# A change to a kernel

A Trainium2 kernel in raw Bass. Each change is traced through the code before it is run; then its result is given, and at the end why.

## The inputs

From the reference program:

~~~python
kernel_name = 'mk_sandwich_d1_jaxref_r8_5503b9'
~~~

The reference program's inputs, by name, type and shape:

~~~text
L0_attn_inputs: float32 [1, 2048, 512]
L0_attn_conv_w: float32 [3, 512, 384]
L0_attn_conv_b: float32 [384]
L0_attn_wq: float32 [128, 16, 64]
L0_attn_bq: float32 [16, 64]
L0_attn_wk: float32 [128, 16, 64]
L0_attn_bk: float32 [16, 64]
L0_attn_wv: float32 [128, 16, 64]
L0_attn_bv: float32 [16, 64]
L0_attn_wo: float32 [16, 64, 128]
L0_attn_bo: float32 [128]
L0_attn_proj_w: float32 [128, 512]
L0_attn_proj_b: float32 [512]
L0_ffn_W: float32 [512, 512]
L0_ffn_b: float32 [512]
L0_ffn_A: float32 [8, 16, 512]
L0_ffn_B: float32 [8, 512, 16]
L0_ffn_router_W: float32 [8, 512]
L0_ffn_router_b: float32 [8]
~~~

## The kernel

This version passes the check below. Parts that the changes do not touch are left out, as marked.

~~~python
from contextlib import ExitStack
import concourse.bass as bass
from concourse import mybir
F32 = mybir.dt.float32
F32R = mybir.dt.float32r
BF16 = mybir.dt.bfloat16
ALU = mybir.AluOpType
ACT = mybir.ActivationFunctionType
AX_X = mybir.AxisListType.X
P = 128
EPS = 1e-5
MASKED = -1e9
# ... lines 13 to 20 left out
):
    _, L, D = x.shape
    C, H, E = wq.shape
    TAPS = conv_w.shape[0]
    NE, R = lora_a.shape[:2]
    KT = D // P
    NBLK = L // P
    GB = 4
    GT = GB * P
    NG = NBLK // GB
    NP = H // 2
    NK = TAPS * KT
# ... lines 33 to 39 left out
    with ExitStack() as ctx:
        def sb(name, shape, dt=F32, scope=ctx):
            return scope.enter_context(nc.sbuf_tensor(name, shape, dt))
        def bank(name):
            return ctx.enter_context(nc.psum_tensor(name, [P, 512], F32))
        def sem(name):
            return ctx.enter_context(nc.semaphore(name))
        x1 = sb("x1", [P, NBLK, D])
# ... lines 48 to 57 stand in the diff
        acc = sb("acc", [P, D])
        ones = sb("ones", [P, P])
        ph1 = ExitStack()
        cw_hi = sb("cw_hi", [P, NK, 3 * C], F32R, ph1)
        cw_lo = sb("cw_lo", [P, NK, 3 * C], F32R, ph1)
# ... lines 63 to 89 left out
        wv_hi, wv_lo = sb("wv_hi", [P, H * E], F32R), sb("wv_lo", [P, H * E], F32R)
        wo_hi, wo_lo = sb("wo_hi", [P, NP, C], F32R), sb("wo_lo", [P, NP, C], F32R)
        pj_hi, pj_lo = sb("pj_hi", [P, D], F32R), sb("pj_lo", [P, D], F32R)
        NB = 3 * NP + 3 + 1
        bias_rows, biases, bq_sc = sb("bias_rows", [NB, P]), sb("biases", [P, NB]), sb("bq_sc", [P, NP])
        bk_sb, bv_sb = biases[:, NP:2 * NP], biases[:, 2 * NP:3 * NP]
        conv_bias, bo_sb = biases[:, 3 * NP:3 * NP + 3], biases[:, 3 * NP + 3:NB]
        pb_sb = sb("pb_sb", [P, D])
        ident16 = sb("ident16", [P, P], BF16)
        mask16 = sb("mask16", [P, 4 * P], BF16)
# ... lines 100 to 110 stand in the diff
        probs = sb("probs", [P, 2, 8, P])
        pT = sb("pT", [P, 8, P])
        ctx_hi, ctx_lo = sb("ctx_hi", [P, 2, GT], F32R), sb("ctx_lo", [P, 2, GT], F32R)
        o_hi, o_lo = sb("o_hi", [P, GT], F32R), sb("o_lo", [P, GT], F32R)
        S_BANK = [bank("scores0"), bank("scores1")]
        Q_BANK, K_BANK = bank("proj_q"), bank("proj_k")
# ... lines 117 to 124 stand in the diff
        out_done = [sem(f"out_done{i}") for i in range(GB)]
        pool_const, dve_const, bias_done = sem("pool_const"), sem("dve_const"), sem("bias_done")
        bias_full = sem("bias_full")
        w_hi_done, w_split = sem("w_hi_done"), sem("w_split")
        edge_zero, edge_step, edge_n, edge_full = sem("edge_zero"), sem("edge_step"), sem("edge_n"), sem("edge_full")
        edge_hi_done, edge_split = sem("edge_hi_done"), sem("edge_split")
        edge_var, edge_rstd = sem("edge_var"), sem("edge_rstd")
        ln1_raw, ln1_stats, ln1_var, ln1_rstd = sem("ln1_raw"), sem("ln1_stats"), sem("ln1_var"), sem("ln1_rstd")
# ... lines 133 to 140 stand in the diff
        pv_full, ctx_hi_done, ctx_split, o_used = sem("pv_full"), sem("ctx_hi_done"), sem("ctx_split"), sem("o_used")
        oacc_full, o_hi_done, o_split, pj_full, pj_evac = sem("oacc_full"), sem("o_hi_done"), sem("o_split"), sem("pj_full"), sem("pj_evac")
        lno_raw, lno_stats, lno_var, lno_rstd = sem("lno_raw"), sem("lno_stats"), sem("lno_var"), sem("lno_rstd")
        on_ready, x1_ready = sem("on_ready"), sem("x1_ready")
        ln2_raw, ln2_stats, ln2_var, ln2_rstd, ln2_kept = sem("ln2_raw"), sem("ln2_stats"), sem("ln2_var"), sem("ln2_rstd"), sem("ln2_kept")
        xm_ready, acc_done = sem("xm_ready"), sem("acc_done")
# ... lines 147 to 152 left out
        y_full, y_ready, y_raw, y_stats, y_var, y_rstd = sem("y_full"), sem("y_ready"), sem("y_raw"), sem("y_stats"), sem("y_var"), sem("y_rstd")
# ... lines 154 to 171 left out
        NW = len(splits)
        def landing(i):
# ... lines 174 to 179 stand in the diff
        block = ctx.enter_context(nc.Block())
# ... lines 181 to 214 left out
        def rsqrt_chain(pool, n, stats_sem, var_sem, done_sem, count, mv, ve, rs, half):
            pool.wait_ge(stats_sem, count)
            nc.gpsimd.tensor_tensor(ve, mv, eps_sb[0:ve.shape[0], 0:n], ALU.add).then_inc(var_sem, 1)
            pool.wait_ge(var_sem, count)
            nc.gpsimd.tensor_tensor(rs, ve, half, ALU.pow).then_inc(done_sem, 1)
        @block.gpsimd
        def _(pool):
            nc.gpsimd.memset(edge[:, :], 0.0).then_inc(edge_zero, 1)
            nc.gpsimd.memset(ident[:, :], 0.0).then_inc(pool_const, 1)
            nc.gpsimd.memset(neg_half[:, :], -0.5).then_inc(pool_const, 1)
            nc.gpsimd.memset(eps_sb[:, :], EPS).then_inc(pool_const, 1)
# ... lines 226 to 241 stand in the diff
                                    pattern=[[0, 4], [-1, P]], channel_multiplier=1).then_inc(pool_const, 1)
            nc.gpsimd.affine_select(out=rowmask[:, 0:1], in_=rowmask[:, 0:1], compare_op=ALU.is_ge, fill=0.0,
                                    base=-Q_START, pattern=[[0, 1]], channel_multiplier=1).then_inc(pool_const, 1)
            nc.gpsimd.affine_select(out=rowmask[:, NBLK - 1:NBLK], in_=rowmask[:, NBLK - 1:NBLK],
                                    compare_op=ALU.is_ge, fill=0.0, base=P - 1 + Q_END, pattern=[[0, 1]],
                                    channel_multiplier=-1).then_inc(pool_const, 1)
            def halo(g, at_edge):
                pool.wait_ge(edge_split, 1)
# ... lines 250 to 259 stand in the diff
                    for h in range(2):
                        pool.wait_ge(rinv_ready, 16 * g + (2 * p + h + 1))
                        part = probs[:, p % 2, 4 * h:4 * h + 4, :]
# ... lines 263 to 288 stand in the diff
            nc.gpsimd.affine_select(out=expert[:, :], in_=expert[:, :], compare_op=ALU.is_ge, fill=0.0, base=0,
# ... lines 290 to 293 left out
            with pool.Fori(0, NBLK // NY) as i:
# ... lines 295 to 303 stand in the diff
        @block.scalar
        def _(act):
            for n, src in enumerate((bq, bk, bv)):
                act.dma_start(bias_rows[n * NP:(n + 1) * NP, :], src.rearrange("(p two) e -> p (two e)", two=2)).then_inc(small_in, 16)
# ... lines 308 to 321 left out
            nc.scalar.activation(edge_hi[:, :, :], V_BANK[:, 0:KT * 2 * NG].rearrange("p (k t) -> p k t", k=KT),
                                 ACT.Copy).then_inc(edge_hi_done, 1)
            act.wait_ge(bias_full, 1)
            nc.scalar.activation(biases[:, :], S_BANK[0][:, 0:NB], ACT.Copy).then_inc(bias_done, 1)
            nc.scalar.activation(bq_sc[:, :], S_BANK[0][:, 0:NP], ACT.Copy, scale=SCALE).then_inc(bias_done, 1)
# ... lines 327 to 385 stand in the diff
            for k in range(KT):
                act.wait_ge(wT_full, k + 1)
                nc.scalar.activation(wT[:, k, :], T_BANK[k % 2][:, :], ACT.Copy).then_inc(wT_ready, 1)
# ... lines 389 to 406 left out
            with act.Fori(0, NBLK // 2) as i:
                n0 = 2 * i
                for s in range(2):
# ... lines 410 to 417 stand in the diff
                dve.wait_ge(raw, count)
            def x_block(n):
# ... lines 420 to 435 stand in the diff
                nc.vector.tensor_tensor(xt_lo[:, :, 1 + b * P:1 + (b + 1) * P], bk[:, :].rearrange("p (k t) -> p k t", k=KT),
                                        xt_hi[:, :, 1 + b * P:1 + (b + 1) * P].bitcast(F32), ALU.subtract).then_inc(xt_split, 1)
# ... lines 438 to 443 left out
            ln1_statistics(0)
            dve.wait_ge(edge_in, 16 * (2 * NG - 2))
# ... lines 446 to 458 stand in the diff
                                    edge_hi[:, :, :].bitcast(F32), ALU.subtract).then_inc(edge_split, 1)
            for i in range(GB, NW):
                split_lo(i)
# ... lines 462 to 479 stand in the diff
                                        op=ALU.max, axis=AX_X, negate=True).then_inc(nmax_ready, 1)
# ... lines 481 to 560 stand in the diff
            def stat(n, c):
                if type(n) is int:
                    return stats2[:, n, c:c + 1]
# ... lines 564 to 595 left out
            def y_statistics(n, s, n_done):
                dve.wait_ge(y_full, n + 1)
                if n_done is not None:
# ... lines 599 to 610 stand in the diff
                for s in range(NY):
# ... lines 612 to 626 left out
        def _(pe):
            def three(bank_ap, lhs_hi, lhs_lo, rhs_hi, rhs_lo, start, stop):
                nc.tensor.matmul(bank_ap, lhs_hi, rhs_hi, start=start, stop=False)
                nc.tensor.matmul(bank_ap, lhs_hi, rhs_lo, start=False, stop=False)
# ... lines 631 to 637 stand in the diff
                pe.wait_ge(xn_ready, b + 1)
                if b >= 2:
                    pe.wait_ge(xt_split, b - 1)
# ... lines 641 to 647 left out
            nc.tensor.transpose(S_BANK[0][:, 0:NB], bias_rows[:, :], ident[0:NB, 0:NB]).then_inc(bias_full, 1)
            pe.wait_ge(bias_done, 2)
# ... lines 650 to 678 stand in the diff
                    if h == 0 and p > 0:
                        pe.wait_ge(ptA_ready, 8 * g + p)
                    if h == 1 and p > 0:
                        pe.wait_ge(ptB_ready, 8 * g + p)
# ... lines 683 to 700 stand in the diff
                if p == 0 and not first:
                    pe.wait_ge(o_split, g)
# ... lines 703 to 753 stand in the diff
            group(NG - 1, False, True)
            pe.wait_ge(ffn_in, 16 * N_FFN)
            for k in range(KT):
                if k >= 2:
                    pe.wait_ge(wT_ready, k - 1)
                for t in range(KT):
                    last = nc.tensor.transpose(T_BANK[k % 2][:, t * P:(t + 1) * P], w_raw[:, t, k * P:(k + 1) * P], ident[:, :])
                last.then_inc(wT_full, 1)
# ... lines 762 to 767 stand in the diff
            pe.wait_ge(acc_done, NBLK)
            for k in range(KT):
                last = nc.tensor.matmul(O_BANK[:, k * P:(k + 1) * P], acc[:, k * P:(k + 1) * P], ones[:, :], start=True, stop=True)
# ... lines 771 to 829 left out
~~~

## The check

Each version is built for the chip and then run in the instruction-level simulator with its race detector on. The run must end, and the outputs must be finite and agree with the reference within bounds. A version can fail by a data race, a semaphore race, a deadlock, NaN or inf, wrong values, a read of memory that it has not written, or a refusal by the build. The simulator fills memory that was never written with NaN and refuses most reads of bytes that still belong to an earlier tile.

## Change 1, to the kernel above

~~~diff
--- before.py
+++ after.py
@@ -48,10 +48,12 @@
         rows = sb("rows", [P, GB, D])
         ident = sb("ident", [P, P])
         stats2 = sb("stats2", [P, NBLK, 2])
-        bn_raw = sb("bn_raw", [P, GB, 6])
-        bn_mv = sb("bn_mv", [P, GB, 2])
-        var_eps = sb("var_eps", [P, GB])
-        rstd = sb("rstd", [P, GB])
+        def norm_set(name):
+            return (sb(f"{name}_raw_sb", [P, GB, 6]), sb(f"{name}_mv", [P, GB, 2]), sb(f"{name}_ve", [P, GB]),
+                    sb(f"{name}_rs", [P, GB]))
+        raw_1, mv_1, ve_1, rs_1 = norm_set("in")
+        raw_o, mv_o, ve_o, rs_o = norm_set("attn")
+        raw_2, mv_2, ve_2, rs_2 = norm_set("mid")
         neg_half, eps_sb = sb("neg_half", [P, GB]), sb("eps_sb", [P, GB])
         rowmask = sb("rowmask", [P, NBLK])
         mrstd = sb("mrstd", [P, GB])
@@ -100,11 +102,11 @@
         edge = sb("edge", [2 * NG, D])
         edge_bn, edge_mv = sb("edge_bn", [2 * NG, 6]), sb("edge_mv", [2 * NG, 2])
         edge_hi, edge_lo = sb("edge_hi", [P, KT, 2 * NG], F32R), sb("edge_lo", [P, KT, 2 * NG], F32R)
+        xn = sb("xn", [P, 2, D])
         xt_hi, xt_lo = sb("xt_hi", [P, KT, GT + 2], F32R), sb("xt_lo", [P, KT, GT + 2], F32R)
         qkv_hi, qkv_lo = sb("qkv_hi", [P, 3, GT], F32R), sb("qkv_lo", [P, 3, GT], F32R)
         vh = sb("vh", [P, GB, H * E])
-        q_hi, q_lo = sb("q_hi", [P, GT], F32R), sb("q_lo", [P, GT], F32R)
-        k_hi, k_lo = sb("k_hi", [P, GB, 2, P], F32R), sb("k_lo", [P, GB, 2, P], F32R)
+        qT, kT = sb("qT", [P, 2, GT]), sb("kT", [P, 2, GT])
         nmax = sb("nmax", [P, 2, 8])
         rsum = sb("rsum", [P, 2, 8])
         rinv = sb("rinv", [P, 2, 8])
@@ -117,8 +119,9 @@
         T_BANK = [bank("trans0"), bank("trans1")]
         V_BANK = bank("context")
         O_BANK = bank("attn_out")
-        CONV_BANK = [T_BANK[0], T_BANK[1], V_BANK]
-        PJ_BANK = [Q_BANK, K_BANK]
+        CONV_BANK = [Q_BANK, K_BANK, V_BANK]
+        VH_BANK = [T_BANK[0], T_BANK[1], V_BANK]
+        PJ_BANK = S_BANK
         x_first, x_rest, edge_in, small_in = sem("x_first"), sem("x_rest"), sem("edge_in"), sem("small_in")
         w_in = [sem(f"w_in{i}") for i in range(4)]
         ffn_in = sem("ffn_in")
@@ -133,8 +136,7 @@
         xn_ready, xt_full, xt_hi_done, xt_split = sem("xn_ready"), sem("xt_full"), sem("xt_hi_done"), sem("xt_split")
         halo_done, conv_full, qkv_hi_done, qkv_split = sem("halo_done"), sem("conv_full"), sem("qkv_hi_done"), sem("qkv_split")
         v_full, vh_ready = sem("v_full"), sem("vh_ready")
-        q_full, k_full, q_hi_done, k_hi_done = sem("q_full"), sem("k_full"), sem("q_hi_done"), sem("k_hi_done")
-        q_split, k_split = sem("q_split"), sem("k_split")
+        q_full, k_full, q_ready, k_ready = sem("q_full"), sem("k_full"), sem("q_ready"), sem("k_ready")
         s_full, nmax_ready, exp_done, rinv_ready = sem("s_full"), sem("nmax_ready"), sem("exp_done"), sem("rinv_ready")
         pn_ready, t_full = sem("pn_ready"), sem("t_full")
         ptA_ready, ptB_ready = sem("ptA_ready"), sem("ptB_ready")
@@ -174,6 +176,7 @@
             return vh[:, i % 4, 0:splits[i][2]]
         CH = [2, 0, 1]
         X_SLOTS = [3, 4, 5, 6]
+        QK_AFTER = [1, 5]
         LORA_BANK = [T_BANK[0], T_BANK[1], V_BANK, S_BANK[1]]
         N_SMALL = 6
         N_FFN = KT + 5
@@ -226,16 +229,14 @@
             pool.wait_ge(pool_const, 3)
             nc.gpsimd.affine_select(out=ident[:, :], in_=ident[:, :], compare_op=ALU.not_equal, fill=1.0,
                                     base=0, pattern=[[-1, P]], channel_multiplier=1).then_inc(pool_const, 1)
-            rsqrt_chain(pool, GB, ln1_stats, ln1_var, ln1_rstd, 1, bn_mv[:, :, 1], var_eps[:, :], rstd[:, :], neg_half[:, :])
+            rsqrt_chain(pool, GB, ln1_stats, ln1_var, ln1_rstd, 1, mv_1[:, :, 1], ve_1[:, :], rs_1[:, :], neg_half[:, :])
             rsqrt_chain(pool, 1, edge_n, edge_var, edge_rstd, 1, edge_mv[:, 1:2], edge_bn[:, 0:1], edge_bn[:, 1:2],
                         neg_half[0:2 * NG, 0:1])
             pool.wait_ge(pool_const, 4)
             nc.gpsimd.tensor_copy(ident16[:, :], ident[:, :]).then_inc(pool_const, 1)
             nc.gpsimd.memset(mask16[:, :], 0.0).then_inc(pool_const, 1)
             nc.gpsimd.memset(rowmask[:, :], 1.0).then_inc(pool_const, 1)
-            nc.gpsimd.memset(acc[:, :], 0.0).then_inc(pool_const, 1)
-            nc.gpsimd.memset(ones[:, :], 1.0).then_inc(pool_const, 1)
-            pool.wait_ge(pool_const, 9)
+            pool.wait_ge(pool_const, 7)
             nc.gpsimd.affine_select(out=mask16[:, :].rearrange("p (a k) -> p a k", k=P),
                                     in_=mask16[:, :].rearrange("p (a k) -> p a k", k=P),
                                     compare_op=ALU.is_ge, fill=MASKED, base=0,
@@ -250,10 +251,29 @@
                 for dst, src in ((xt_hi, edge_hi), (xt_lo, edge_lo)):
                     nc.gpsimd.tensor_copy(dst[:, :, 0:GT + 2:GT + 1], src[:, :, at_edge]).then_inc(halo_done, 1)
             halo(0, slice(0, 2))
-            def group(g, last):
-                if not last:
-                    rsqrt_chain(pool, GB, ln1_stats, ln1_var, ln1_rstd, g + 2, bn_mv[:, :, 1], var_eps[:, :],
-                                rstd[:, :], neg_half[:, :])
+            def x1_sums(g1, before):
+                for b in range(GB):
+                    pool.wait_ge(on_ready, before + (b + 1))
+                    xb = x1[:, bass.ds(4 * g1 + b, 1), :].rearrange("p a d -> p (a d)")
+                    nc.gpsimd.tensor_tensor(xb, xb, rows[:, b, :], ALU.add).then_inc(x1_ready, 1)
+            def x1_scales(g1, n):
+                rsqrt_chain(pool, GB, ln2_stats, ln2_var, ln2_rstd, n, mv_2[:, :, 1], ve_2[:, :],
+                            rs_2[:, :], neg_half[:, :])
+                pool.wait_ge(ln2_rstd, n)
+                nc.gpsimd.tensor_tensor(mrstd[:, :], rs_2[:, :], rowmask[:, bass.ds(4 * g1, 4)], ALU.mult).then_inc(ln2_kept, 1)
+                nc.gpsimd.tensor_copy(stats2[:, bass.ds(4 * g1, 4), 0], mv_2[:, :, 0]).then_inc(ln2_kept, 1)
+                nc.gpsimd.tensor_copy(stats2[:, bass.ds(4 * g1, 4), 1], rs_2[:, :]).then_inc(ln2_kept, 1)
+            def row_sums(before):
+                for b in range(GB):
+                    pool.wait_ge(xm_ready, before + (b + 1))
+                    if b > 0:
+                        pool.wait_ge(acc_done, before + b)
+                    nc.gpsimd.tensor_tensor(acc[:, :], acc[:, :], rows[:, b, :], ALU.add).then_inc(acc_done, 1)
+            def attn_scales(n):
+                rsqrt_chain(pool, GB, lno_stats, lno_var, lno_rstd, n, mv_o[:, :, 1], ve_o[:, :],
+                            rs_o[:, :], neg_half[:, :])
+            def group(g, first, last):
+                if not last:
                     pool.wait_ge(conv_full, 3 * g + 3)
                     halo(g + 1, bass.ds(2 * g + 2, 2))
                 for p in range(NP):
@@ -263,26 +283,25 @@
                         nc.gpsimd.tensor_tensor(
                             part, part, rinv[:, p % 2, 4 * h:4 * h + 4].unsqueeze(2).broadcast_to([P, 4, P]),
                             ALU.mult).then_inc(pn_ready, 1)
-                rsqrt_chain(pool, GB, lno_stats, lno_var, lno_rstd, g + 1, bn_mv[:, :, 1], var_eps[:, :],
-                            rstd[:, :], neg_half[:, :])
-                for b in range(GB):
-                    pool.wait_ge(on_ready, 4 * g + (b + 1))
-                    xb = x1[:, bass.ds(4 * g + b, 1), :].rearrange("p a d -> p (a d)")
-                    nc.gpsimd.tensor_tensor(xb, xb, rows[:, b, :], ALU.add).then_inc(x1_ready, 1)
-                rsqrt_chain(pool, GB, ln2_stats, ln2_var, ln2_rstd, g + 1, bn_mv[:, :, 1], var_eps[:, :],
-                            rstd[:, :], neg_half[:, :])
-                pool.wait_ge(ln2_rstd, g + 1)
-                nc.gpsimd.tensor_tensor(mrstd[:, :], rstd[:, :], rowmask[:, bass.ds(4 * g, 4)], ALU.mult).then_inc(ln2_kept, 1)
-                nc.gpsimd.tensor_copy(stats2[:, bass.ds(4 * g, 4), 0], bn_mv[:, :, 0]).then_inc(ln2_kept, 1)
-                nc.gpsimd.tensor_copy(stats2[:, bass.ds(4 * g, 4), 1], rstd[:, :]).then_inc(ln2_kept, 1)
-                for b in range(GB):
-                    pool.wait_ge(xm_ready, 4 * g + (b + 1))
-                    if b > 0:
-                        pool.wait_ge(acc_done, 4 * g + b)
-                    nc.gpsimd.tensor_tensor(acc[:, :], acc[:, :], rows[:, b, :], ALU.add).then_inc(acc_done, 1)
-            with pool.Fori(0, NG - 1) as g:
-                group(g, False)
-            group(NG - 1, True)
+                    if p == 0 and not first:
+                        attn_scales(g)
+                    if p == 1 and not last:
+                        rsqrt_chain(pool, GB, ln1_stats, ln1_var, ln1_rstd, g + 2, mv_1[:, :, 1], ve_1[:, :],
+                                    rs_1[:, :], neg_half[:, :])
+                    if p == 1 and not first:
+                        x1_sums(g - 1, 4 * g - 4)
+                    if p == 3 and not first:
+                        x1_scales(g - 1, g)
+                    if p == 4 and not first:
+                        row_sums(4 * g - 4)
+            group(0, True, False)
+            with pool.Fori(1, NG - 1) as g:
+                group(g, False, False)
+            group(NG - 1, False, True)
+            attn_scales(NG)
+            x1_sums(NG - 1, 4 * NG - 4)
+            x1_scales(NG - 1, NG)
+            row_sums(4 * NG - 4)
             pool.wait_ge(conv_full, 3 * NG)
             nc.gpsimd.memset(expert[:, :], 1.0).then_inc(exp_mark, 1)
             pool.wait_ge(exp_mark, 1)
@@ -295,9 +314,9 @@
                 n0 = NY * i
                 for s in range(NY):
                     pool.wait_ge(y_stats, n0 + (s + 1))
-                    nc.gpsimd.tensor_tensor(var_eps[:, s:s + 1], bn_mv[:, s, 1:2], eps_sb[:, 0:1], ALU.add).then_inc(y_var, 1)
+                    nc.gpsimd.tensor_tensor(ve_o[:, s:s + 1], mv_o[:, s, 1:2], eps_sb[:, 0:1], ALU.add).then_inc(y_var, 1)
                     pool.wait_ge(y_var, n0 + (s + 1))
-                    nc.gpsimd.tensor_tensor(rstd[:, s:s + 1], var_eps[:, s:s + 1], neg_half[:, s:s + 1], ALU.pow).then_inc(y_rstd, 1)
+                    nc.gpsimd.tensor_tensor(rs_o[:, s:s + 1], ve_o[:, s:s + 1], neg_half[:, s:s + 1], ALU.pow).then_inc(y_rstd, 1)
                     pool.wait_ge(yn_ready, n0 + (s + 1))
                     xb = x1[:, bass.ds(n0 + s, 1), :].rearrange("p a d -> p (a d)")
                     nc.gpsimd.tensor_tensor(rows[:, s, :], rows[:, s, :], xb, ALU.add).then_inc(res_ready, 1)
@@ -327,59 +346,58 @@
             for i in range(GB, NW):
                 split_hi(i)
             act.wait_ge(bias_done, 2)
-            def evac_q(g, p):
+            def evac_qk(g, p):
                 act.wait_ge(q_full, 8 * g + (p + 1))
-                nc.scalar.activation(q_hi[:, :], Q_BANK[:, :], ACT.Identity, bias=bq_sc[:, p:p + 1]).then_inc(q_hi_done, 1)
-            def evac_k(g, p):
+                nc.scalar.activation(qT[:, p % 2, :], Q_BANK[:, :], ACT.Identity, bias=bq_sc[:, p:p + 1]).then_inc(q_ready, 1)
                 act.wait_ge(k_full, 8 * g + (p + 1))
-                for h in range(2):
-                    r = slice(E * h, E * h + E)
-                    nc.scalar.activation(k_hi[r, :, h, :], K_BANK[r, :].rearrange("p (b k) -> p b k", b=GB),
-                                         ACT.Identity, bias=bk_sb[r, p:p + 1]).then_inc(k_hi_done, 1)
+                nc.scalar.activation(kT[:, p % 2, :], K_BANK[:, :], ACT.Identity, bias=bk_sb[:, p:p + 1]).then_inc(k_ready, 1)
             def exps(g, p, h):
                 act.wait_ge(nmax_ready, 16 * g + (2 * p + h + 1))
                 if p >= 2:
                     act.wait_ge(t_full, 16 * g + (2 * (p - 2) + h + 1))
-                for j in range(4):
-                    c = 4 * h + j
-                    last = nc.scalar.activation(probs[:, p % 2, c, :], S_BANK[h][:, j * P:(j + 1) * P], ACT.Exp,
+                for b in range(GB):
+                    c = 4 * h + b
+                    last = nc.scalar.activation(probs[:, p % 2, c, :], S_BANK[h][:, b * P:(b + 1) * P], ACT.Exp,
                                                 bias=nmax[:, p % 2, c:c + 1], accum_out=rsum[:, p % 2, c:c + 1])
                 last.then_inc(exp_done, 1)
+            def conv_hi(m, n):
+                act.wait_ge(conv_full, n)
+                nc.scalar.activation(qkv_hi[:, m, :], CONV_BANK[m][:, :], ACT.Identity,
+                                     bias=conv_bias[:, CH[m]:CH[m] + 1]).then_inc(qkv_hi_done, 1)
+            def context_hi(g, p):
+                act.wait_ge(pv_full, 8 * g + (p + 1))
+                if p >= 2:
+                    act.wait_ge(o_used, (NP - 1) * g + (p - 1))
+                nc.scalar.activation(ctx_hi[:, p % 2, :], V_BANK[:, :], ACT.Identity,
+                                     bias=bv_sb[:, p:p + 1]).then_inc(ctx_hi_done, 1)
             def group(g, last):
-                for m in range(3):
-                    act.wait_ge(conv_full, 3 * g + (m + 1))
-                    nc.scalar.activation(qkv_hi[:, m, :], CONV_BANK[m][:, :], ACT.Identity,
-                                         bias=conv_bias[:, CH[m]:CH[m] + 1]).then_inc(qkv_hi_done, 1)
-                evac_q(g, 0)
-                evac_k(g, 0)
                 for u in range(2 * GB):
                     act.wait_ge(v_full, 8 * g + (u + 1))
-                    nc.scalar.activation(vh[:, u // 2, (u % 2) * 512:(u % 2) * 512 + 512], T_BANK[u % 2][:, :],
+                    nc.scalar.activation(vh[:, u // 2, (u % 2) * 512:(u % 2) * 512 + 512], VH_BANK[u % 3][:, :],
                                          ACT.Copy).then_inc(vh_ready, 1)
-                for p in range(NP + 1):
-                    if p < NP:
-                        exps(g, p, 0)
-                    if p + 1 < NP:
-                        evac_q(g, p + 1)
+                    if u in QK_AFTER:
+                        evac_qk(g, QK_AFTER.index(u))
+                for p in range(NP):
+                    exps(g, p, 0)
+                    exps(g, p, 1)
+                    if p + 2 < NP:
+                        evac_qk(g, p + 2)
                     if p >= 1:
-                        act.wait_ge(t_full, 16 * g + 2 * p)
-                        nc.scalar.activation(pT[:, 4:8, :], T_BANK[1][:, :].rearrange("p (a k) -> p a k", a=4),
-                                             ACT.Copy).then_inc(ptB_ready, 1)
-                    if p + 1 < NP:
-                        evac_k(g, p + 1)
-                    if p < NP:
-                        exps(g, p, 1)
-                    if p >= 1:
-                        act.wait_ge(pv_full, 8 * g + p)
-                        if p >= 3:
-                            act.wait_ge(o_used, (NP - 1) * g + (p - 2))
-                        nc.scalar.activation(ctx_hi[:, (p - 1) % 2, :], V_BANK[:, :], ACT.Identity,
-                                             bias=bv_sb[:, p - 1:p]).then_inc(ctx_hi_done, 1)
+                        context_hi(g, p - 1)
                     if not last and p in X_SLOTS:
                         b = X_SLOTS.index(p)
                         xt_hi_part(4 * g + (GB + b + 1), b, T_BANK[0])
+                if not last:
+                    conv_hi(0, 3 * g + 4)
+                context_hi(g, NP - 1)
+                if not last:
+                    conv_hi(1, 3 * g + 5)
                 act.wait_ge(oacc_full, g + 1)
                 nc.scalar.activation(o_hi[:, :], O_BANK[:, :], ACT.Identity, bias=bo_sb[:, 0:1]).then_inc(o_hi_done, 1)
+                if not last:
+                    conv_hi(2, 3 * g + 6)
+            for m in range(3):
+                conv_hi(m, m + 1)
             with act.Fori(0, NG - 1) as g:
                 group(g, False)
             group(NG - 1, True)
@@ -410,8 +428,8 @@
                     x2_hi(n0 + (s + 1), s)
         @block.vector
         def _(dve):
-            nc.vector.memset(k_hi[:, :, :, :].bitcast(F32), 0.0).then_inc(dve_const, 1)
-            nc.vector.memset(k_lo[:, :, :, :].bitcast(F32), 0.0).then_inc(dve_const, 1)
+            nc.vector.memset(acc[:, :], 0.0).then_inc(dve_const, 1)
+            nc.vector.memset(ones[:, :], 1.0).then_inc(dve_const, 1)
             def raw_waited(raw, count):
                 count = count if type(count) is int else dve.to_reg(count)
                 dve.wait_ge(dve_const, 2)
@@ -420,16 +438,20 @@
                 if type(n) is int:
                     return x1[:, n, :]
                 return x1[:, bass.ds(n, 1), :].rearrange("p a d -> p (a d)")
+            def aggregate(raw, mv, raw_sem, count, done):
+                raw_waited(raw_sem, count)
+                for b in range(GB):
+                    last = nc.vector.bn_aggr(mv[:, b, :], raw[:, b, :])
+                last.then_inc(done, 1)
             def ln1_statistics(gg):
                 for b in range(GB):
-                    nc.vector.bn_stats(bn_raw[:, b, :], x_block(4 * gg + b)).then_inc(ln1_raw, 1)
-                raw_waited(ln1_raw, 4 * gg + GB)
-                for b in range(GB):
-                    last = nc.vector.bn_aggr(bn_mv[:, b, :], bn_raw[:, b, :])
-                last.then_inc(ln1_stats, 1)
-            def normed(gg, b):
+                    nc.vector.bn_stats(raw_1[:, b, :], x_block(4 * gg + b)).then_inc(ln1_raw, 1)
+                aggregate(raw_1, mv_1, ln1_raw, 4 * gg + GB, ln1_stats)
+            def normed(gg, b, n_free):
                 dve.wait_ge(ln1_rstd, gg + 1)
-                nc.vector.tensor_scalar(rows[:, b, :], x_block(4 * gg + b), bn_mv[:, b, 0:1], rstd[:, b:b + 1],
+                if n_free is not None:
+                    dve.wait_ge(xt_full, n_free)
+                nc.vector.tensor_scalar(xn[:, b % 2, :], x_block(4 * gg + b), mv_1[:, b, 0:1], rs_1[:, b:b + 1],
                                         ALU.subtract, ALU.mult).then_inc(xn_ready, 1)
             def xt_lo_part(n, b, bk):
                 dve.wait_ge(xt_hi_done, n)
@@ -446,13 +468,15 @@
             nc.vector.bn_stats(edge_bn[:, :], edge[:, :]).then_inc(edge_step, 1)
             dve.wait_ge(edge_step, 1)
             nc.vector.bn_aggr(edge_mv[:, :], edge_bn[:, :]).then_inc(edge_n, 1)
-            for b in range(GB):
-                normed(0, b)
+            for b in range(2):
+                normed(0, b, None)
             dve.wait_ge(edge_rstd, 1)
             nc.vector.tensor_scalar(edge[:, :], edge[:, :], edge_mv[:, 0:1], edge_bn[:, 1:2],
                                     ALU.subtract, ALU.mult).then_inc(edge_step, 1)
             for b in range(GB):
                 xt_lo_part(b + 1, b, T_BANK[b % 2])
+                if b < 2:
+                    normed(0, b + 2, b + 1)
                 split_lo(b)
             dve.wait_ge(edge_hi_done, 1)
             nc.vector.tensor_tensor(edge_lo[:, :, :], V_BANK[:, 0:KT * 2 * NG].rearrange("p (k t) -> p k t", k=KT),
@@ -462,18 +486,11 @@
             dve.wait_ge(small_in, 16 * N_SMALL)
             dve.wait_ge(bias_done, 2)
             dve.wait_ge(x_rest, 16 * (NG - 1))
-            def lo_q(g, p):
-                dve.wait_ge(q_hi_done, 8 * g + (p + 1))
-                nc.vector.scalar_tensor_tensor(out=q_lo[:, :], in0=Q_BANK[:, :], scalar=bq_sc[:, p:p + 1],
-                                               in1=q_hi[:, :].bitcast(F32), op0=ALU.add, op1=ALU.subtract).then_inc(q_split, 1)
-            def lo_k(g, p):
-                for h in range(2):
-                    r = slice(E * h, E * h + E)
-                    dve.wait_ge(k_hi_done, 16 * g + (2 * p + h + 1))
-                    nc.vector.scalar_tensor_tensor(
-                        out=k_lo[r, :, h, :], in0=K_BANK[r, :].rearrange("p (b k) -> p b k", b=GB),
-                        scalar=bk_sb[r, p:p + 1], in1=k_hi[r, :, h, :].bitcast(F32),
-                        op0=ALU.add, op1=ALU.subtract).then_inc(k_split, 1)
+            def conv_lo(m, n):
+                dve.wait_ge(qkv_hi_done, n)
+                nc.vector.scalar_tensor_tensor(
+                    out=qkv_lo[:, m, :], in0=CONV_BANK[m][:, :], scalar=conv_bias[:, CH[m]:CH[m] + 1],
+                    in1=qkv_hi[:, m, :].bitcast(F32), op0=ALU.add, op1=ALU.subtract).then_inc(qkv_split, 1)
             def row_max(g, p, h):
                 dve.wait_ge(s_full, 16 * g + (2 * p + h + 1))
                 nc.vector.tensor_reduce(nmax[:, p % 2, 4 * h:4 * h + 4], S_BANK[h][:, :].rearrange("p (a k) -> p a k", a=4),
@@ -481,80 +498,92 @@
             def row_inv(g, p, h):
                 dve.wait_ge(exp_done, 16 * g + (2 * p + h + 1))
                 nc.vector.reciprocal(rinv[:, p % 2, 4 * h:4 * h + 4], rsum[:, p % 2, 4 * h:4 * h + 4]).then_inc(rinv_ready, 1)
-            def group(g, first, last):
-                for m in range(3):
-                    dve.wait_ge(qkv_hi_done, 3 * g + (m + 1))
-                    nc.vector.scalar_tensor_tensor(
-                        out=qkv_lo[:, m, :], in0=CONV_BANK[m][:, :], scalar=conv_bias[:, CH[m]:CH[m] + 1],
-                        in1=qkv_hi[:, m, :].bitcast(F32), op0=ALU.add, op1=ALU.subtract).then_inc(qkv_split, 1)
-                lo_q(g, 0)
-                lo_k(g, 0)
-                if not first and not last:
-                    dve.wait_ge(ln2_kept, 3 * g)
-                    dve.wait_ge(acc_done, 4 * g)
-                if not last:
-                    ln1_statistics(g + 1)
-                for p in range(NP + 1):
-                    if p < NP:
-                        row_max(g, p, 0)
-                    if 1 <= p:
-                        row_inv(g, p - 1, 1)
-                    if p >= 2:
-                        ctx_lo_part(g, p - 2)
-                    if p < NP:
-                        row_max(g, p, 1)
-                    if p >= 1:
-                        dve.wait_ge(t_full, 16 * g + (2 * p - 1))
-                        nc.vector.tensor_copy(pT[:, 0:4, :], T_BANK[0][:, :].rearrange("p (a k) -> p a k", a=4)).then_inc(ptA_ready, 1)
-                    if p + 1 < NP:
-                        lo_q(g, p + 1)
-                    if p < NP:
-                        row_inv(g, p, 0)
-                    if p + 1 < NP:
-                        lo_k(g, p + 1)
-                    if not last and p + 1 in X_SLOTS:
-                        normed(g + 1, X_SLOTS.index(p + 1))
-                    if not last and p in X_SLOTS:
-                        b = X_SLOTS.index(p)
-                        xt_lo_part(4 * g + (GB + b + 1), b, T_BANK[0])
-                ctx_lo_part(g, NP - 1)
-                dve.wait_ge(o_hi_done, g + 1)
-                nc.vector.scalar_tensor_tensor(out=o_lo[:, :], in0=O_BANK[:, :], scalar=bo_sb[:, 0:1],
-                                               in1=o_hi[:, :].bitcast(F32), op0=ALU.add, op1=ALU.subtract).then_inc(o_split, 1)
-                for b in range(GB):
-                    dve.wait_ge(pj_full, 4 * g + (b + 1))
-                    nc.vector.tensor_tensor(rows[:, b, :], PJ_BANK[b % 2][:, :], pb_sb[:, :], ALU.add).then_inc(pj_evac, 1)
-                for b in range(GB):
-                    dve.wait_ge(pj_evac, 4 * g + (b + 1))
-                    nc.vector.bn_stats(bn_raw[:, b, :], rows[:, b, :]).then_inc(lno_raw, 1)
-                raw_waited(lno_raw, 4 * g + GB)
-                for b in range(GB):
-                    done = nc.vector.bn_aggr(bn_mv[:, b, :], bn_raw[:, b, :])
-                done.then_inc(lno_stats, 1)
-                dve.wait_ge(lno_rstd, g + 1)
-                for b in range(GB):
-                    nc.vector.tensor_scalar(rows[:, b, :], rows[:, b, :], bn_mv[:, b, 0:1], rstd[:, b:b + 1],
-                                            ALU.subtract, ALU.mult).then_inc(on_ready, 1)
-                for b in range(GB):
-                    dve.wait_ge(x1_ready, 4 * g + (b + 1))
-                    nc.vector.bn_stats(bn_raw[:, b, :], x_block(4 * g + b)).then_inc(ln2_raw, 1)
-                raw_waited(ln2_raw, 4 * g + GB)
-                for b in range(GB):
-                    done = nc.vector.bn_aggr(bn_mv[:, b, :], bn_raw[:, b, :])
-                done.then_inc(ln2_stats, 1)
-                dve.wait_ge(ln2_kept, 3 * g + 1)
-                for b in range(GB):
-                    nc.vector.tensor_scalar(rows[:, b, :], x_block(4 * g + b), bn_mv[:, b, 0:1], mrstd[:, b:b + 1],
-                                            ALU.subtract, ALU.mult).then_inc(xm_ready, 1)
-            def ctx_lo_part(g, p):
+            def probs_back(g, p, h):
+                dve.wait_ge(t_full, 16 * g + (2 * p + h + 1))
+                nc.vector.tensor_copy(pT[:, 4 * h:4 * h + 4, :], T_BANK[h][:, :].rearrange("p (a k) -> p a k", a=4)
+                                      ).then_inc(ptA_ready if h == 0 else ptB_ready, 1)
+            def context_lo(g, p):
                 dve.wait_ge(ctx_hi_done, 8 * g + (p + 1))
                 nc.vector.scalar_tensor_tensor(out=ctx_lo[:, p % 2, :], in0=V_BANK[:, :], scalar=bv_sb[:, p:p + 1],
                                                in1=ctx_hi[:, p % 2, :].bitcast(F32), op0=ALU.add,
                                                op1=ALU.subtract).then_inc(ctx_split, 1)
+            def attn_statistics(n):
+                for b in range(GB):
+                    nc.vector.bn_stats(raw_o[:, b, :], rows[:, b, :]).then_inc(lno_raw, 1)
+                aggregate(raw_o, mv_o, lno_raw, 4 * n, lno_stats)
+            def attn_norm(n):
+                dve.wait_ge(lno_rstd, n)
+                for b in range(GB):
+                    nc.vector.tensor_scalar(rows[:, b, :], rows[:, b, :], mv_o[:, b, 0:1], rs_o[:, b:b + 1],
+                                            ALU.subtract, ALU.mult).then_inc(on_ready, 1)
+            def x1_statistics(n, before):
+                for b in range(GB):
+                    dve.wait_ge(x1_ready, before + (b + 1))
+                    nc.vector.bn_stats(raw_2[:, b, :], x_block(before + b)).then_inc(ln2_raw, 1)
+                aggregate(raw_2, mv_2, ln2_raw, 4 * n, ln2_stats)
+            def x1_averaged(n, before):
+                dve.wait_ge(ln2_kept, 3 * n)
+                for b in range(GB):
+                    nc.vector.tensor_scalar(rows[:, b, :], x_block(before + b), mv_2[:, b, 0:1], mrstd[:, b:b + 1],
+                                            ALU.subtract, ALU.mult).then_inc(xm_ready, 1)
+            def group(g, first, last):
+                for p in range(NP):
+                    if p >= 1:
+                        row_inv(g, p - 1, 1)
+                    if p >= 2:
+                        context_lo(g, p - 2)
+                    row_max(g, p, 0)
+                    row_max(g, p, 1)
+                    if p >= 1:
+                        probs_back(g, p - 1, 0)
+                        probs_back(g, p - 1, 1)
+                    row_inv(g, p, 0)
+                    if p == 0 and not first:
+                        attn_statistics(g)
+                    if p == 1 and not first:
+                        attn_norm(g)
+                    if p == 1 and not last:
+                        ln1_statistics(g + 1)
+                    if p == 3 and not first:
+                        x1_statistics(g, 4 * g - 4)
+                    if p == 4 and not first:
+                        x1_averaged(g, 4 * g - 4)
+                    if not last and p + 1 in X_SLOTS:
+                        b = X_SLOTS.index(p + 1)
+                        normed(g + 1, b, 4 * g + (b + 3))
+                    if not last and p in X_SLOTS:
+                        b = X_SLOTS.index(p)
+                        xt_lo_part(4 * g + (GB + b + 1), b, T_BANK[0])
+                row_inv(g, NP - 1, 1)
+                context_lo(g, NP - 2)
+                if not last:
+                    conv_lo(0, 3 * g + 4)
+                probs_back(g, NP - 1, 0)
+                probs_back(g, NP - 1, 1)
+                context_lo(g, NP - 1)
+                if not last:
+                    conv_lo(1, 3 * g + 5)
+                dve.wait_ge(o_hi_done, g + 1)
+                nc.vector.scalar_tensor_tensor(out=o_lo[:, :], in0=O_BANK[:, :], scalar=bo_sb[:, 0:1],
+                                               in1=o_hi[:, :].bitcast(F32), op0=ALU.add, op1=ALU.subtract).then_inc(o_split, 1)
+                if not last:
+                    conv_lo(2, 3 * g + 6)
+                if not first:
+                    dve.wait_ge(acc_done, 4 * g)
+                for b in range(GB):
+                    dve.wait_ge(pj_full, 4 * g + (b + 1))
+                    nc.vector.tensor_tensor(rows[:, b, :], PJ_BANK[b % 2][:, :], pb_sb[:, :], ALU.add).then_inc(pj_evac, 1)
+                dve.wait_ge(pj_evac, 4 * g + GB)
+            for m in range(3):
+                conv_lo(m, m + 1)
             group(0, True, False)
             with dve.Fori(1, NG - 1) as g:
                 group(g, False, False)
             group(NG - 1, False, True)
+            attn_statistics(NG)
+            attn_norm(NG)
+            x1_statistics(NG, 4 * NG - 4)
+            x1_averaged(NG, 4 * NG - 4)
             def x2_norm(n, s):
                 nc.vector.tensor_scalar(x2n[:, s, :], x_block(n), stat(n, 0), stat(n, 1),
                                         ALU.subtract, ALU.mult).then_inc(x2_ready, 1)
@@ -599,12 +628,12 @@
                     dve.wait_ge(out_done[s], n_done)
                 nc.vector.tensor_tensor(rows[:, s, :], Y_BANK[s % 2][:, :], y_bias[:, :], ALU.add).then_inc(y_ready, 1)
                 dve.wait_ge(y_ready, n + 1)
-                nc.vector.bn_stats(bn_raw[:, s, :], rows[:, s, :]).then_inc(y_raw, 1)
+                nc.vector.bn_stats(raw_o[:, s, :], rows[:, s, :]).then_inc(y_raw, 1)
                 raw_waited(y_raw, n + 1)
-                nc.vector.bn_aggr(bn_mv[:, s, :], bn_raw[:, s, :]).then_inc(y_stats, 1)
+                nc.vector.bn_aggr(mv_o[:, s, :], raw_o[:, s, :]).then_inc(y_stats, 1)
             def y_norm(n, s):
                 dve.wait_ge(y_rstd, n + 1)
-                nc.vector.tensor_scalar(rows[:, s, :], rows[:, s, :], bn_mv[:, s, 0:1], rstd[:, s:s + 1],
+                nc.vector.tensor_scalar(rows[:, s, :], rows[:, s, :], mv_o[:, s, 0:1], rs_o[:, s:s + 1],
                                         ALU.subtract, ALU.mult).then_inc(yn_ready, 1)
             x2_lo(1, 0)
             def ffn_rows(n0, rounds, first, last):
@@ -631,7 +660,7 @@
                 return nc.tensor.matmul(bank_ap, lhs_lo, rhs_hi, start=False, stop=stop)
             def x_transposes(bk, b):
                 for k in range(KT):
-                    last = nc.tensor.transpose(bk[:, k * P:(k + 1) * P], rows[:, b, k * P:(k + 1) * P], ident[:, :])
+                    last = nc.tensor.transpose(bk[:, k * P:(k + 1) * P], xn[:, b % 2, k * P:(k + 1) * P], ident[:, :])
                 last.then_inc(xt_full, 1)
             pe.wait_ge(pool_const, 4)
             for b in range(GB):
@@ -650,29 +679,45 @@
             pe.wait_ge(w_split, NH)
             pe.wait_ge(edge_split, 1)
             pe.wait_ge(dve_const, 2)
-            pe.wait_ge(pool_const, 12)
-            def project_qk(g, p, w_wait):
-                if w_wait:
-                    pe.wait_ge(w_split, w_wait)
-                if p > 0:
-                    pe.wait_ge(q_split, 8 * g + p)
-                    pe.wait_ge(k_split, 16 * g + 2 * p)
+            pe.wait_ge(pool_const, 10)
+            def convolve(m, gg, before):
+                if m == 0:
+                    pe.wait_ge(xt_split, 4 * gg + GB)
+                    pe.wait_ge(halo_done, 2 * gg + 2)
+                if before is not None:
+                    pe.wait_ge((q_ready, k_ready, ctx_split)[m], 8 * before)
+                for k in range(NK):
+                    c = slice(CH[m] * P, (CH[m] + 1) * P)
+                    t = slice(k // KT, k // KT + GT)
+                    done = three(CONV_BANK[m][:, :], cw_hi[:, k, c], cw_lo[:, k, c], xt_hi[:, k % KT, t],
+                                 xt_lo[:, k % KT, t], k == 0, k == NK - 1)
+                done.then_inc(conv_full, 1)
+            def project_qk(g, p):
+                if p == 0:
+                    pe.wait_ge(qkv_split, 3 * g + 3)
+                else:
+                    pe.wait_ge(q_ready, 8 * g + p)
+                    pe.wait_ge(k_ready, 8 * g + p)
                 c = slice(p * P, (p + 1) * P)
                 three(Q_BANK[:, :], wq_hi[:, c], wq_lo[:, c], qkv_hi[:, 1, :], qkv_lo[:, 1, :], True, True).then_inc(q_full, 1)
                 three(K_BANK[:, :], wk_hi[:, c], wk_lo[:, c], qkv_hi[:, 2, :], qkv_lo[:, 2, :], True, True).then_inc(k_full, 1)
             def scores(g, p, first):
-                pe.wait_ge(q_split, 8 * g + (p + 1))
-                pe.wait_ge(k_split, 16 * g + (2 * p + 2))
+                pe.wait_ge(q_ready, 8 * g + (p + 1))
+                pe.wait_ge(k_ready, 8 * g + (p + 1))
+                if p > 0:
+                    pe.wait_ge(exp_done, 16 * g + 2 * p)
+                elif not first:
+                    pe.wait_ge(pj_evac, 4 * g)
                 for h in range(2):
-                    if p > 0 or not first:
-                        pe.wait_ge(exp_done, 16 * g + (2 * p + h - 1 if p > 0 else 0))
                     nc.tensor.matmul(S_BANK[h][:, :], ident16[:, :], mask16[:, :], start=True, stop=False)
-                    for b in range(2 * h, 2 * h + 2):
-                        t = slice(b * P, (b + 1) * P)
-                        last = three(S_BANK[h][:, (b % 2) * 256:(b % 2) * 256 + 256], q_hi[:, t], q_lo[:, t],
-                                     k_hi[:, b, :, :].rearrange("p h k -> p (h k)"),
-                                     k_lo[:, b, :, :].rearrange("p h k -> p (h k)"), False, b % 2 == 1)
-                    last.then_inc(s_full, 1)
+                for b in range(GB):
+                    t = slice(b * P, (b + 1) * P)
+                    for h in range(2):
+                        r = slice(E * h, E * h + E)
+                        done = nc.tensor.matmul(S_BANK[h][:, t], qT[r, p % 2, t], kT[r, p % 2, t],
+                                                start=False, stop=b == GB - 1)
+                        if b == GB - 1:
+                            done.then_inc(s_full, 1)
             def transpose_probs(g, p):
                 for h in range(2):
                     pe.wait_ge(pn_ready, 16 * g + (2 * p + h + 1))
@@ -683,18 +728,16 @@
                     for j in range(4):
                         last = nc.tensor.transpose(T_BANK[h][:, j * P:(j + 1) * P], probs[:, p % 2, 4 * h + j, :], ident[:, :])
                     last.then_inc(t_full, 1)
-            def context(g, p, first):
-                if p > 0 or not first:
+            def context(g, p):
+                if p > 0:
                     pe.wait_ge(ctx_split, 8 * g + p)
-                for b in range(GB):
-                    if b == 0:
-                        pe.wait_ge(ptA_ready, 8 * g + (p + 1))
-                    if b == 2:
-                        pe.wait_ge(ptB_ready, 8 * g + (p + 1))
+                pe.wait_ge(ptA_ready, 8 * g + (p + 1))
+                pe.wait_ge(ptB_ready, 8 * g + (p + 1))
+                for b in range(GB):
                     for h in range(2):
                         last = nc.tensor.matmul(V_BANK[E * h:E * h + E, b * P:(b + 1) * P],
                                                 vh[:, b, (2 * p + h) * E:(2 * p + h + 1) * E],
-                                                pT[:, 2 * b + h, :], start=True, stop=True)
+                                                pT[:, 4 * h + b, :], start=True, stop=True)
                 last.then_inc(pv_full, 1)
             def project_out(g, p, first):
                 pe.wait_ge(ctx_split, 8 * g + (p + 1))
@@ -703,51 +746,61 @@
                 last = three(O_BANK[:, :], wo_hi[:, p, :], wo_lo[:, p, :], ctx_hi[:, p % 2, :], ctx_lo[:, p % 2, :],
                              p == 0, p == NP - 1)
                 last.then_inc(o_used if p < NP - 1 else oacc_full, 1)
+            def values(g, u, first):
+                if u == 0:
+                    pe.wait_ge(qkv_split, 3 * g + 3)
+                    if not first:
+                        pe.wait_ge(ptA_ready, 8 * g)
+                        pe.wait_ge(ptB_ready, 8 * g)
+                if u >= 3:
+                    pe.wait_ge(vh_ready, 8 * g + (u - 2))
+                t = slice((u // 2) * P, (u // 2 + 1) * P)
+                c = slice((u % 2) * 512, (u % 2) * 512 + 512)
+                three(VH_BANK[u % 3][:, :], qkv_hi[:, 0, t], qkv_lo[:, 0, t], wv_hi[:, c], wv_lo[:, c],
+                      True, True).then_inc(v_full, 1)
             def group(g, first, last):
-                pe.wait_ge(xt_split, 4 * g + GB)
-                pe.wait_ge(halo_done, 2 * g + 2)
-                for m in range(3):
-                    for k in range(NK):
-                        c = slice(CH[m] * P, (CH[m] + 1) * P)
-                        t = slice(k // KT, k // KT + GT)
-                        done = three(CONV_BANK[m][:, :], cw_hi[:, k, c], cw_lo[:, k, c], xt_hi[:, k % KT, t],
-                                     xt_lo[:, k % KT, t], k == 0, k == NK - 1)
-                    done.then_inc(conv_full, 1)
-                pe.wait_ge(qkv_split, 3 * g + 3)
-                if not first:
-                    pe.wait_ge(pj_evac, 4 * g)
-                project_qk(g, 0, NW)
                 for u in range(2 * GB):
-                    if u >= 2:
-                        pe.wait_ge(vh_ready, 8 * g + (u - 1))
-                    t = slice((u // 2) * P, (u // 2 + 1) * P)
-                    c = slice((u % 2) * 512, (u % 2) * 512 + 512)
-                    three(T_BANK[u % 2][:, :], qkv_hi[:, 0, t], qkv_lo[:, 0, t], wv_hi[:, c], wv_lo[:, c],
-                          True, True).then_inc(v_full, 1)
-                for p in range(NP + 2):
-                    if p < NP:
-                        scores(g, p, first)
-                    if p + 1 < NP:
-                        project_qk(g, p + 1, 0)
+                    values(g, u, first)
+                    if u in QK_AFTER:
+                        project_qk(g, QK_AFTER.index(u))
+                for p in range(NP):
+                    scores(g, p, first)
                     if p == 1:
                         pe.wait_ge(vh_ready, 8 * g + 8)
                     if not last and p - 1 in X_SLOTS:
                         pe.wait_ge(xt_split, 4 * g + (GB + X_SLOTS.index(p - 1) + 1))
-                    if 1 <= p <= NP:
+                    if p >= 1:
                         transpose_probs(g, p - 1)
-                        context(g, p - 1, first)
+                    if p + 2 < NP:
+                        project_qk(g, p + 2)
+                    if p >= 1:
+                        context(g, p - 1)
                     if p >= 2:
                         project_out(g, p - 2, first)
                     if not last and p in X_SLOTS:
                         b = X_SLOTS.index(p)
                         pe.wait_ge(xn_ready, 4 * g + (GB + b + 1))
                         x_transposes(T_BANK[0], b)
+                if not last:
+                    convolve(0, g + 1, g + 1)
+                transpose_probs(g, NP - 1)
+                project_out(g, NP - 2, first)
+                context(g, NP - 1)
+                if not last:
+                    convolve(1, g + 1, g + 1)
+                project_out(g, NP - 1, first)
+                if not last:
+                    convolve(2, g + 1, g + 1)
+                pe.wait_ge(exp_done, 16 * g + 16)
                 pe.wait_ge(o_split, g + 1)
                 for b in range(GB):
                     if b >= 2:
                         pe.wait_ge(pj_evac, 4 * g + (b - 1))
                     t = slice(b * P, (b + 1) * P)
                     three(PJ_BANK[b % 2][:, :], o_hi[:, t], o_lo[:, t], pj_hi[:, :], pj_lo[:, :], True, True).then_inc(pj_full, 1)
+            for m in range(3):
+                convolve(m, 0, None)
+            pe.wait_ge(w_split, NW)
             group(0, True, False)
             with pe.Fori(1, NG - 1) as g:
                 group(g, False, False)
@@ -762,6 +815,7 @@
             for t in range(KT):
                 last = nc.tensor.transpose(V_BANK[:, t * P:(t + 1) * P], b_raw[:, t, :, :].rearrange("p e r -> p (e r)"), ident[:, :])
             last.then_inc(bT_full, 1)
+            pe.wait_ge(pj_evac, 4 * NG)
             for k in range(KT):
                 last = nc.tensor.transpose(S_BANK[0][:, k * NE:(k + 1) * NE], r_raw[:, k * P:(k + 1) * P], ident[0:NE, 0:NE])
             last.then_inc(bT_full, 1)
~~~

### Trace

1. The hunks in order.
   - `bn_raw/bn_mv/var_eps/rstd` become three sets, `_1`, `_o` and `_2`.
   - `xn [P,2,D]` is added, and `qT/kT [P,2,GT]` replace `q_hi/q_lo/k_hi/k_lo`.
   - CONV moves to Q, K, V; VH uses T0, T1, V; PJ uses S0, S1.
   - `q_ready/k_ready` replace four semaphores, and `QK_AFTER=[1,5]` is new.
   - Pool drops two memsets, so its wait goes from 9 to 7. Its norm work for group g-1 moves into group g at p=0,1,3,4.
   - ACT gets `evac_qk`, `conv_hi` and `context_hi`, with the next group's convolution in the tail.
   - DVE memsets `acc` and `ones`, and its group is reordered likewise.
   - PE gets `convolve`, `values`, 64-row scores, and a `pj_evac, 4 * NG` wait before the S0 transposes.

2. Constants. Pool now counts ident, neg_half, eps (3), ident select (4), ident16, mask16, rowmask (7), then three selects (10). PE waits `pool_const, 10`, which agrees. `acc` is written by DVE and first read by Pool in `row_sums`. That waits on `xm_ready`, which DVE raises after `raw_waited` passed `dve_const` 2. PE waits `dve_const, 2` before using `ones`.

3. Space. With D=512, q/k pieces gave back 4+8 KiB. `qT/kT` take 8 KiB and `xn` 4 KiB. The net is the two extra norm sets, 320 bytes. The total cannot be formed from the printed lines.

4. Startup. DVE does `normed(0,0)` and `(0,1)`, then after `xt_lo_part(1)` does `normed(0,2,1)`, waiting `xt_full` 1. PE b=2 waits `xn_ready` 3 and `xt_split` 1, and both arrive. The ACT lines are left out. Inside group g, `normed(g+1,0)` waits `xt_full` 4g+3, the transpose of block b=2 of the previous set, which held slot 0. For b=2 the wait is 4g+5, which PE raises at p=3, and DVE needs it at p=4.

5. Do the layouts still match? `S_BANK[h]` now holds head h with four blocks, c=4h+b. `exps`, `nmax`, `rsum`, `rinv`, Pool's `part` and the transposes all use 4h+j. `context` reads `pT[:, 4 * h + b, :]` against `vh[:, b, ...]`. The mask matmul starts all 512 columns of each bank and the b matmuls accumulate with start=False. Each bank has one start, so no second clear occurs. `qT[r]` and `kT[r]` share partitions 64h..64h+63 and dtype F32. The two row tiles write different banks, so the row-tile collision the Trainium skill's PSUM page warns of does not arise.

6. Convolution banks. `convolve(0,g+1)` waits `q_ready` 8g+8, that is `evac_qk(g,7)`, and Q_BANK has only ACT as reader. m=1 waits `k_ready` 8g+8; m=2 waits `ctx_split` 8g+8, after both V_BANK readers. Counts: `conv_full` is 3 before group 0, then `conv_hi(0, 3g+4)` and on. `values(g+1,0)` waits `qkv_split` 3g+6, which covers all three, and so covers `project_qk(g+1,0)` into Q and K.

7. VH banks. u=3 waits `vh_ready` 8g+1 (T0), u=5 waits 8g+3 (V), u=7 waits 8g+5 (T1). At u=0 of a later group T0/T1 wait `ptA/ptB` 8g, and the X use of T0 ended at `xt_split`, waited by `convolve(0)`. Context p=0 comes after `vh_ready, 8 * g + 8`.

8. qT slots. `evac_qk(g,p+2)` overwrites slot p%2 while `scores(p)` may read it? ACT has passed `exps(g,p,1)`, whose `nmax_ready` follows `s_full` of the last score matmul. The next group's slots are older still. PE's `project_qk(p+2)` waits `q_ready` 8g+p+2, raised in ACT iteration p-1.

9. Probabilities. `exps(p)` for p>=2 waits `t_full` of p-2. For p=0,1 of the next group the removed ACT wait on `t_full` needs a substitute: `context_hi(g,7)` waits `pv_full` 8g+8, and that context follows all transposes in PE order. `pT` is overwritten by `probs_back(p)` after `t_full(p)`; PE placed `context(p-1)` earlier, and the TensorE page states matmuls complete in program order. `rinv` reuse follows the same `t_full` chain.

10. X transposes into T0. At p=3 `context(2)` has waited ptA 8g+3, then `x_transposes` runs. At p=4 PE waits `xt_split` 4g+5 before `transpose_probs(3)`. After p=6 the wait is at p=7. The writes to `xt_hi` follow the current group's convolution in PE order through `xt_full`, and Pool's halo waits `conv_full, 3 * g + 3`.

11. Contexts. `context_hi(p)` waits `o_used` 7g+p-1, so `project_out(p-2)` is done. For p=7 that is 7g+6, reached by `project_out(5)` at PE iteration 7. In the next group the `oacc_full` wait on ACT protects both slots.

12. Norm chain, middle trip g=1.
    - DVE p=0 aggregates into `mv_o` (`lno_raw` 4), and Pool `attn_scales(1)` answers.
    - `attn_norm(1)` runs at p=1; Pool `x1_sums(0,0)` waits `on_ready` 1..4.
    - DVE p=3 waits `x1_ready` 1..4; Pool p=3 gives `ln2_kept` 3.
    - DVE p=4 waits 3 and raises `xm_ready`; Pool p=4 reaches `acc_done` 4.
    - DVE's tail waits `acc_done` 4 before overwriting `rows`.
    
    Group 0 skips this and the epilogue runs n=NG with before=4NG-4. The first addition to `acc` in each set has no wait of its own, but DVE's tail wait on `acc_done` orders it through `xm_ready`.

13. Could this interleaving deadlock? Pool p=0 needs rinv(0,1), raised at DVE p=1 start, after `attn_statistics`, which needs nothing from Pool. DVE p=1 then needs pn(0,1) through `t_full`, already unblocked, and `lno_rstd`, next on Pool. DVE p=2 needs `ln1_rstd` g+2: Pool p=1 gives it after rinv(1,1), raised at p=2 start. DVE p=3 needs `x1_ready`, given by Pool at p=1. DVE p=4 needs `ln2_kept`, given by Pool after rinv(3,1), raised at p=4 start. No cycle.

14. Tail. PE: conv0, transposes 7, project_out(6), context(7), conv1, project_out(7), conv2, PJ. ACT: conv_hi0, context_hi7, conv_hi1, o_hi, conv_hi2. DVE: rinv, context_lo6, conv_lo0, probs_back, context_lo7, conv_lo1, o_lo, conv_lo2, PJ. Each consumer stands in the producers' order. PJ on S banks waits `exp_done` 16g+16, and the next scores wait `pj_evac` 4g under the new g.

15. After the groups. T and V are evacuated by the waits before context and project_out(7); S0 has its new wait. The freed `cw` region is used after `conv_full` 3*NG on Pool; the loader's wait is left out. `mv_o/rs_o` serve the y norms with one writer each.

16. Weighing: no count or order fails. Open points are left-out lines, space and the builder's handling of `4 * g - 4` expressions. The riskiest access is PJ output in the S banks, closed by `pe.wait_ge(exp_done, 16 * g + 16)` and, on the other side, `pe.wait_ge(pj_evac, 4 * g)`. The forecast is a pass.

Verdict before the run: it passes the check (chance of passing: 83 in 100).

### Result

The version passed the check.

## Why change 1 passed

A near version failed with a data race:

~~~text
PsumBankConflict: PSUM bank conflict (core 0): PE WRITE(scores0) and the earlier DVE READ(scores0) both use PSUM bank 0, partitions 0-31, and nothing orders them: the earlier instruction is DVE instruction #408 and engine PE is only synchronized with DVE instructions through #407.
Prior Instruction I-1821 : DVE TensorTensor wait:S[pj_full]>=15 out=[dt.float32@rows_set+1024:[[2048, 128], [1, 512]]] in=[dt.float32@scores0_set:[[512, 128], [1, 512]], dt.float32@pb_sb_set:[[512, 128], [1, 512]]] op=AluOpType.add  update:S[pj_evac]++1
[cut]
~~~

From that version to this one:

~~~diff
--- before.py
+++ after.py
@@ -574,8 +574,5 @@
                     dve.wait_ge(pj_full, 4 * g + (b + 1))
                     nc.vector.tensor_tensor(rows[:, b, :], PJ_BANK[b % 2][:, :], pb_sb[:, :], ALU.add).then_inc(pj_evac, 1)
-                if last:
-                    dve.wait_ge(pj_evac, 4 * NG)
-                else:
-                    dve.wait_ge(pj_evac, 4 * g + GB)
+                dve.wait_ge(pj_evac, 4 * g + GB)
             for m in range(3):
                 conv_lo(m, m + 1)
@@ -819,4 +816,5 @@
                 last = nc.tensor.transpose(V_BANK[:, t * P:(t + 1) * P], b_raw[:, t, :, :].rearrange("p e r -> p (e r)"), ident[:, :])
             last.then_inc(bT_full, 1)
+            pe.wait_ge(pj_evac, 4 * NG)
             for k in range(KT):
                 last = nc.tensor.transpose(S_BANK[0][:, k * NE:(k + 1) * NE], r_raw[:, k * P:(k + 1) * P], ident[0:NE, 0:NE])
~~~

The easiest place to break is scores0 after the last group. `PJ_BANK = S_BANK` makes DVE read it in `nc.vector.tensor_tensor(rows[:, b, :], PJ_BANK[b % 2][:, :], ...)`, and PE next writes it with the `r_raw` transposes. In the passing version `pe.wait_ge(pj_evac, 4 * NG)` stands before those transposes, so all evacuations are complete.

The near version lacks that line. Its message names DVE #408, which waits `pj_full` >= 15 and writes `rows_set+1024`. That is b=2 of the last group (4*3+3 = 15, with NG = 4), read from scores0. PE's last earlier `pj_evac` wait, at b=3, is `4 * g + (b - 1)` = 14. It covers b=0 and b=1 only, which is why the message says "only synchronized with DVE instructions through #407". The added wait asks for 16.

Before change 1 PJ used Q_BANK and K_BANK, so these transposes met no projection read in scores0.

The rule that decides is the message's: two engines on one PSUM bank and partitions need an order. The Trainium skill's PSUM page says the same of bank and quadrant. In the loop, `pe.wait_ge(exp_done, 16 * g + 16)` and `pe.wait_ge(pj_evac, 4 * g)` keep both sides ordered. No run shows what happens with either of them removed (not run).

On a chip. No chip run of this version is shown, and a pass in the simulator leaves that open.

The trace in hindsight. The forecast was right. Step 15 met the deciding place ("S0 has its new wait"), and step 14 the in-loop side; neither counted what PE had covered without it, which is 14 of 16.

Step 6 is false in "Q_BANK has only ACT as reader": DVE's `conv_lo(0, ...)` also reads it through `CONV_BANK[0]`. That read is closed by `pe.wait_ge(qkv_split, 3 * g + 3)`, before the projections.

Step 16 ranked the loop's PJ output as riskiest; the near run broke after the loop instead. The pass settles the doubts on space and on the `4 * g - 4` counts in the simulator. Steps 4 and 15 rested partly on left-out lines.

To carry over. When a change moves an output to other PSUM banks, follow each newly used bank past the last loop trip to its next writer, and count whether that writer's engine has waited for every read, the last ones included.
